# A change to a kernel

A Trainium2 kernel in Tile for eight cores. Each change is traced through the code before it is run; then its result is given, and at the end why.

## The inputs

From the reference program:

~~~python
kernel_name = 'mk_cond_seq_d1_seqx_r2_8215a7'
~~~

The reference program's inputs, by name, type and shape, before any split over the cores:

~~~text
x: bfloat16 [4, 1024, 512]
cond_1024: bfloat16 [4, 512]
L0_cond_g1: bfloat16 [1]
L0_cond_g2: bfloat16 [1]
L0_cond_gq: bfloat16 [1]
L0_cond_gk: bfloat16 [1]
L0_cond_Wqkv: bfloat16 [1536, 512]
L0_cond_bqkv: bfloat16 [1536]
L0_cond_Wproj: bfloat16 [512, 512]
L0_cond_bproj: bfloat16 [512]
L0_cond_Wfc1: bfloat16 [2048, 512]
L0_cond_bfc1: bfloat16 [2048]
L0_cond_Wfc2: bfloat16 [512, 2048]
L0_cond_bfc2: bfloat16 [512]
L0_cond_Wada: bfloat16 [3072, 512]
L0_cond_bada: bfloat16 [3072]
~~~

## The kernel

This version passes the check below.

~~~python
from contextlib import ExitStack
import concourse.bass as bass
import concourse.tile as tile
from concourse import mybir
from concourse.libnrt import (
    get_dma_mask_from_physical,
    logical_to_physical_core_id,
    PhysicalAddress,
)
from concourse.masks import make_identity
BF = mybir.dt.bfloat16
F32 = mybir.dt.float32
AF = mybir.ActivationFunctionType
ALU = mybir.AluOpType
I32 = mybir.dt.int32
ET = mybir.EngineType
D = 512
HD = 32
DM = 2048
T = 1024
CH = 256
NCH = 2
GROUPS = [list(range(8))]
def input_shard_spec() -> dict[str, tuple]:
    eight = ("core_a", "core_b", "hbm")
    return {"L0_cond_Wfc1": (eight, None), "L0_cond_Wfc2": (None, eight)}
def _bits(mask):
    return bin(mask).count("1")
def kernel(tc: tile.TileContext, ins: dict, outs: list) -> None:
    nc = tc.nc
    out = outs[0]
    x = ins["x"]
    cond = ins["cond_1024"]
    W = {k[len("L0_cond_"):]: v for k, v in ins.items() if k.startswith("L0_cond_")}
    pid = nc.partition_id()
    hh = pid % 2
    bb = pid // 2
    consts = tc.sbuf_pool(name="consts", bufs=1)
    sb = tc.sbuf_pool(name="sb", bufs=2)
    ps_sc = tc.psum_pool(name="ps_sc", bufs=2)
    ps_av = tc.psum_pool(name="ps_av", bufs=1)
    ps_m = tc.psum_pool(name="ps_m", bufs=2)
    with consts as cp, sb as sp, ps_sc as psc, ps_av as pav, ps_m as pm, nc.allow_low_precision(
        reason="bf16 storage"
    ):
        out_own = cp.tile([128, 4, D], BF, name="out_own")
        out_all = cp.tile([128, 8, 4, D], BF, name="out_all")
        w1T = cp.tile([128, 8, 4, 256], BF, name="w1T")
        w2T = cp.tile([128, 8, 2, D], BF, name="w2T")
        o_recv = [cp.tile([128, 2, CH], BF, name=f"o_recv{c}") for c in range(NCH)]
        o_send = [cp.tile([128, 2, CH], BF, name=f"o_send{c}") for c in range(NCH)]
        _body(tc, nc, locals())
def _body(tc, nc, env):
    g = dict(env)
    (cp, sp, psc, pav, pm) = (g["cp"], g["sp"], g["psc"], g["pav"], g["pm"])
    x, cond, W, out = g["x"], g["cond"], g["W"], g["out"]
    pid, hh, bb = g["pid"], g["hh"], g["bb"]
    w1T, w2T, o_recv, o_send, out_own, out_all = (
        g["w1T"], g["w2T"], g["o_recv"], g["o_send"], g["out_own"], g["out_all"])
    stack = ExitStack()
    stack2 = ExitStack()
    cc = stack.enter_context(tc.collective(
        replica_groups=GROUPS, shared_outs=[w1T[:], w2T[:]] + [t[:] for t in o_recv],
        sems=2 + NCH))
    w_sem, ex_sem = cc.sems[:2], cc.sems[2:2 + NCH]
    warm = cp.tile([128, 8], F32, name="warm")
    nc.vector.memset(warm[:], 0.0)
    nc.scalar.activation(warm[:], warm[:], AF.Tanh)
    c_r = cp.tile([4, 128], BF, name="c_r")
    nc.sync.dma_start(
        out=c_r[:], in_=cond[bass.ds(bb, 1), :].rearrange("o (t p) -> (o t) p", p=128))
    c_b = cp.tile([128, D], BF, name="c_b")
    vec = cp.tile([128, 128], BF, name="vec")
    nc.vector.memset(vec[:], 0.0)
    gsc = cp.tile([1, 4], BF, name="gsc")
    xv = x.rearrange("b (h t) d -> (b h) t d", h=2)
    xn = [cp.tile([128, 4, D], BF, name=f"xn{i}") for i in range(2)]
    for i in range(2):
        nc.sync.dma_start(
            out=xn[0][:, 2 * i:2 * i + 2, :],
            in_=xv[bass.ds(pid, 1), 256 * i:256 * i + 256].rearrange("o (n p) d -> p (o n) d", p=128))
        if i == 0:
            nc.sync.dma_start(out=c_b[:], in_=cond[bass.ds(bb, 1), :].broadcast_to([128, D]))
    wada = [cp.tile([128, 8, D], BF, name="wada0"), cp.tile([128, 16, D], BF, name="wada1")]
    wadv = W["Wada"].rearrange("(t p) d -> p t d", p=128)
    nc.scalar.dma_start(out=wada[0][:, 4:8, :], in_=wadv[:, 4:8, :])
    nc.scalar.dma_start(out=wada[0][:, 0:4, :], in_=wadv[:, 0:4, :])
    nc.sync.dma_start(
        out=xn[1][:],
        in_=xv[bass.ds(bb * 2 + 1 - hh, 1)].rearrange("o (n p) d -> p (o n) d", p=128))
    wq = cp.tile([128, 6, D], BF, name="wq")
    wqv = W["Wqkv"].rearrange("(s h t p) d -> s h p t d", s=3, h=2, p=128)
    R_BADA, R_BQ, R_BPROJ, R_B1, R_B2 = 16, 40, 44, 48, 64
    rowsv = lambda a: a.rearrange("(t p) -> t p", p=128)
    bqv = W["bqkv"].rearrange("(s h t p) -> s h t p", s=3, h=2, p=128)
    ident = cp.tile([128, 128], BF, name="ident")
    make_identity(nc, ident[:])
    nc.gpsimd.dma_start(out=vec[R_BADA:R_BADA + 24, :], in_=rowsv(W["bada"]))
    for i, k in enumerate(("g1", "g2", "gq", "gk")):
        nc.gpsimd.dma_start(out=gsc[0:1, i:i + 1], in_=W[k].rearrange("(o a) -> o a", o=1))
    nc.gpsimd.dma_start(out=vec[R_BPROJ:R_BPROJ + 4, :], in_=rowsv(W["bproj"]))
    nc.gpsimd.dma_start(out=vec[R_B1:R_B1 + 16, :], in_=rowsv(W["bfc1"]))
    nc.gpsimd.dma_start(out=vec[R_B2:R_B2 + 4, :], in_=rowsv(W["bfc2"]))
    for s in range(2):
        nc.scalar.dma_start(
            out=vec[R_BQ + 2 * s:R_BQ + 2 * s + 2, :],
            in_=bqv[s][bass.ds(hh, 1)].rearrange("o t p -> (o t) p"))
    for s in (1, 0, 2):
        nc.sync.dma_start(
            out=wq[:, 2 * s:2 * s + 2, :],
            in_=wqv[s][bass.ds(hh, 1)].rearrange("o p t d -> p (o t) d"))
    bv_b = cp.tile([128, 256], BF, name="bv_b")
    nc.scalar.dma_start(
        out=bv_b[:],
        in_=bqv[2][bass.ds(hh, 1)].rearrange("o t p -> o (t p)").broadcast_to([128, 256]))
    w1n = cp.tile([128, 2, D], BF, name="w1n")
    w2n = cp.tile([128, 4, 256], BF, name="w2n")
    nc.sync.dma_start(out=w1n[:], in_=W["Wfc1"].rearrange("(t p) d -> p t d", p=128))
    nc.sync.dma_start(out=w2n[:], in_=W["Wfc2"].rearrange("(t p) f -> p t f", p=128))
    nc.sync.dma_start(out=wada[1][:], in_=wadv[:, 8:24, :])
    wpn = cp.tile([128, 4, D], BF, name="wpn")
    wpv = W["Wproj"].rearrange("(t p) (h i) -> h p t i", p=128, h=2)
    nc.sync.dma_start(
        out=wpn[:, :, 0:256], in_=wpv[bass.ds(hh, 1)].rearrange("o p t i -> p (o t) i"))
    nc.sync.dma_start(
        out=wpn[:, :, 256:512], in_=wpv[bass.ds(1 - hh, 1)].rearrange("o p t i -> p (o t) i"))
    ones = cp.tile([128, 128], BF, name="ones")
    nc.vector.memset(ones[:], 1.0)
    blk = cp.tile([128, 4], BF, name="blk")
    nc.vector.memset(blk[:], 0.0)
    for r in range(4):
        nc.vector.memset(blk[32 * r:32 * r + 32, r:r + 1], 1.0)
    mhalf = cp.tile([128, 64], F32, name="mhalf")
    nc.vector.memset(mhalf[:], -0.5)
    wz = cp.tile([128, 512], BF, name="wz")
    nc.vector.memset(wz[:], 0.0)
    wps = pav.tile([128, 512], F32, name="wps", tag="po")
    for i in range(16):
        nc.tensor.matmul(wps[:], wz[:, 0:128], wz[:], start=True, stop=True)
    def big_ps(name, shape, dt):
        return psc.tile(shape, dt, name=name, tag="sc")
    def mis_ps(name, shape, dt):
        return pm.tile(shape, dt, name=name, tag="m")
    pc = mis_ps("pc", [128, 4], BF)
    nc.tensor.transpose(pc[:], c_r[:], ident[0:4, 0:4])
    cT = cp.tile([128, 4], F32, name="cT")
    nc.vector.tensor_copy(cT[:], pc[:])
    thT = cp.tile([128, 4], F32, name="thT")
    nc.scalar.activation(thT[:], cT[:], AF.Tanh, scale=0.5)
    nc.vector.tensor_scalar(thT[:], thT[:], 0.5, 0.5, ALU.mult, ALU.add)
    silT = cp.tile([128, 4], BF, name="silT")
    nc.vector.tensor_tensor(silT[:], thT[:], cT[:], ALU.mult)
    sil = cp.tile([128, D], F32, name="sil")
    nc.scalar.activation(sil[:], c_b[:], AF.Tanh, scale=0.5)
    nc.scalar.preload_act_table(AF.Sqrt)
    ada = cp.tile([128, 24], F32, name="ada")
    wadT = cp.tile([128, 2, 4, 512], BF, name="wadT", tag="hT")
    pada = pav.tile([128, 8], F32, name="pada", tag="psu")
    for hf in (1, 0):
        for d2 in range(2):
            pt = mis_ps("pt_wa", [128, 2, 512], BF)
            for e in range(2):
                for t in range(4):
                    dt = 2 * d2 + e
                    nc.tensor.transpose(
                        pt[:, e, t * 128:t * 128 + 128],
                        wada[0][:, 4 * hf + t, dt * 128:dt * 128 + 128], ident[:])
            if d2 == 0:
                nc.vector.tensor_copy(wadT[:, hf, 0:2, :], pt[:])
            else:
                nc.scalar.copy(wadT[:, hf, 2:4, :], pt[:])
        for t in range(4):
            for dt in range(4):
                nc.tensor.matmul(
                    pada[:, 4 * hf + t:4 * hf + t + 1], wadT[:, hf, dt, t * 128:t * 128 + 128],
                    silT[:, dt:dt + 1], start=dt == 0, stop=dt == 3)
    def ada_rows(js):
        for j in js:
            jk = sp.tile([128, D], BF, name="jk")
            nc.vector.scalar_tensor_tensor(
                jk[:], wada[1][:, j - 8, :], 1.0, sil[:], ALU.mult, ALU.mult,
                accum_out=ada[:, j:j + 1])
    ssx = cp.tile([128, 8], F32, name="ssx")
    rsx = cp.tile([128, 8], F32, name="rsx")
    dg = cp.tile([128, 8, 128], BF, name="dg")
    for h in range(2):
        sl = slice(4 * h, 4 * h + 4)
        for i in range(4 * h, 4 * h + 4):
            junk = sp.tile([128, D], BF, name="junk")
            xi = xn[i // 4][:, i % 4, :]
            if i % 4 == 3:
                nc.vector.scalar_tensor_tensor(
                    junk[:], xi, 1.0, xi, ALU.mult, ALU.mult, accum_out=ssx[:, i:i + 1])
            else:
                nc.scalar.activation(junk[:], xi, AF.Square, accum_out=ssx[:, i:i + 1])
        nc.scalar.activation(rsx[:, sl], ssx[:, sl], AF.Sqrt)
        nc.vector.tensor_scalar(rsx[:, sl], rsx[:, sl], 1e-12, None, ALU.max)
        nc.vector.reciprocal(rsx[:, sl], rsx[:, sl])
        for i in range(4 * h, 4 * h + 4):
            nc.vector.tensor_scalar(dg[:, i, :], ident[:], rsx[:, i:i + 1], None, ALU.mult)
    pv = mis_ps("pv", [128, 128], BF)
    nc.tensor.transpose(pv[:], vec[:], ident[:])
    vT = cp.tile([128, 128], F32, name="vT")
    nc.vector.tensor_copy(vT[:], pv[:])
    pg = mis_ps("pg", [128, 4], F32)
    nc.tensor.matmul(pg[:], ones[0:1, :], gsc[0:1, :], start=True, stop=True)
    gS = cp.tile([128, 4], F32, name="gS")
    nc.vector.tensor_copy(gS[:], pg[:])
    c_k = cp.tile([128, 1], F32, name="c_k")
    nc.vector.tensor_scalar(
        c_k[:], gS[:, 2:3], gS[:, 3:4], float(HD) ** 0.5, ALU.mult, ALU.mult)
    rD = float(D) ** 0.5
    sc1 = cp.tile([128, 4], F32, name="sc1")
    sc2 = cp.tile([128, 4], F32, name="sc2")
    def scales(s_t, off, gi):
        nc.vector.tensor_scalar(s_t[:], ada[:, off:off + 4], 1.0, rD, ALU.add, ALU.mult)
        nc.vector.tensor_scalar(s_t[:], s_t[:], gS[:, gi:gi + 1], None, ALU.mult)
    nc.vector.tensor_tensor(ada[:, 0:8], pada[:], vT[:, R_BADA:R_BADA + 8], ALU.add)
    scales(sc1, 4, 0)
    sh1 = ada[:, 0:4]
    wqT = cp.tile([128, 4, 768], BF, name="wqT")
    for dt in range(4):
        pt = mis_ps("pt_wq", [128, 768], BF)
        for j in (2, 3, 0, 1, 4, 5):
            nc.tensor.transpose(
                pt[:, 128 * j:128 * j + 128], wq[:, j, dt * 128:dt * 128 + 128], ident[:])
        if dt % 2 == 0:
            nc.vector.tensor_copy(wqT[:, dt, :], pt[:])
        else:
            nc.scalar.copy(wqT[:, dt, :], pt[:])
    hT = cp.tile([128, 4, T], BF, name="hT", tag="hT")
    for h in range(2):
        for d2 in range(2):
            if h == 0:
                pt = big_ps("pt_h", [128, 2, 512], F32)
                pts_ = [pt[:, 0], pt[:, 1]]
            elif d2 == 0:
                pts_ = [pav.tile([128, 512], F32, name="pt_h2", tag=t_)[:] for t_ in ("po", "psu")]
            else:
                pts_ = [mis_ps("pt_h3", [128, 512], F32)[:] for _ in range(2)]
            for e in range(2):
                dt = 2 * d2 + e
                for i in range(4):
                    nc.tensor.matmul(
                        pts_[e][:, i * 128:i * 128 + 128], xn[h][:, i, dt * 128:dt * 128 + 128],
                        dg[:, 4 * h + i, :], start=True, stop=True)
                if dt % 2 == 0:
                    nc.vector.tensor_scalar(
                        hT[:, dt, h * 512:h * 512 + 512], pts_[e], sc1[:, dt:dt + 1],
                        sh1[:, dt:dt + 1], ALU.mult, ALU.add)
                else:
                    nc.scalar.activation(
                        hT[:, dt, h * 512:h * 512 + 512], pts_[e], AF.Identity,
                        bias=sh1[:, dt:dt + 1], scale=sc1[:, dt:dt + 1])
    qkT = {}
    raw = {}
    sqs = {}
    pool_ins = []
    rnbs = {}
    v_sb = cp.tile([128, 8, 256], BF, name="v_sb")
    def rsqrt(dst, src, w):
        t = sp.tile([128, 64], F32, name="nt")[:, 0:w]
        nc.vector.tensor_scalar(
            t.bitcast(I32), src.bitcast(I32), 1, None, ALU.logical_shift_right)
        nc.vector.tensor_scalar(
            dst.bitcast(I32), t.bitcast(I32), -1, 0x5F3759DF, ALU.mult, ALU.add)
        for _ in range(3):
            nc.vector.tensor_tensor(t, dst, dst, ALU.mult)
            nc.vector.scalar_tensor_tensor(t, t, -0.5, src, ALU.mult, ALU.mult)
            nc.vector.scalar_tensor_tensor(dst, t, 1.5, dst, ALU.add, ALU.mult)
    def qk_mm(gr, s, h, mk):
        if h == 0:
            raw[s, gr] = cp.tile([128, T], BF, name=f"raw{s}{gr}", tag=f"raw{s}")
        pq = mk("pq", [128, 512], F32)
        for dt in range(4):
            nc.tensor.matmul(
                pq[:], wqT[:, dt, 256 * s + 128 * gr:256 * s + 128 * gr + 128],
                hT[:, dt, h * 512:h * 512 + 512], start=dt == 0, stop=dt == 3)
        bcol = vT[:, R_BQ + 2 * s + gr:R_BQ + 2 * s + gr + 1]
        sq = sp.tile([128, 512], BF, name="sq", bufs=4)
        rsl = raw[s, gr][:, h * 512:h * 512 + 512]
        if gr == 0:
            nc.scalar.activation(sq[:], pq[:], AF.Square, bias=bcol)
        nc.vector.tensor_scalar(rsl, pq[:], bcol, None, ALU.add)
        if gr == 1:
            pool_ins.append(nc.gpsimd.tensor_tensor(sq[:], rsl, rsl, ALU.mult))
        sqs[s, gr, h] = sq
    def qk_ss(gr):
        pss = mis_ps("pss", [128, 2, 8, 4], F32)
        for s in (1, 0):
            for i in range(8):
                nc.tensor.matmul(
                    pss[:, s, i, :], sqs[s, gr, i // 4][:, (i % 4) * 128:(i % 4) * 128 + 128],
                    blk[:], start=True, stop=True)
        ssq = cp.tile([128, 64], F32, name="ssq", tag="ssq")
        rn = cp.tile([128, 64], F32, name="rn", tag="rn")
        pssf = pss[:].rearrange("p s a b -> p (s a b)")
        if gr == 0:
            nc.scalar.activation(rn[:], pssf, AF.Sqrt)
            nc.vector.tensor_scalar(rn[:], rn[:], 1e-12, None, ALU.max)
            nc.vector.reciprocal(rn[:], rn[:])
        else:
            nc.vector.tensor_scalar(ssq[:], pssf, 1e-24, None, ALU.max)
            rsqrt(rn[:], ssq[:], 64)
        rnb = cp.tile([128, 2, 8, 4, HD], BF, name=f"rnb{gr}", tag="rnb")
        for s in (1, 0):
            dst = rnb[:, s].rearrange("p a b e -> p (a b) e")
            src = rn[:, 32 * s:32 * s + 32].unsqueeze(2).broadcast_to([128, 32, HD])
            if gr == 0 and s == 0:
                nc.scalar.copy(dst, src)
            else:
                nc.vector.tensor_copy(dst, src)
        rnbs[gr] = rnb
        for s in (0, 1):
            qkT[s, gr] = cp.tile([128, T], BF, name=f"qkT{s}{gr}")
    def qk_norm(gr, s, part, mk):
        tiles = [4 * part + i for i in range(4)] if s == 1 else [
            2 * part, 2 * part + 1, 4 + 2 * part, 5 + 2 * part]
        pb = mk("pb", [128, 2, 256], F32)
        for i, t in enumerate(tiles):
            nc.tensor.matmul(
                pb[:, i // 2, (i % 2) * 128:(i % 2) * 128 + 128],
                rnbs[gr][:, s, t].rearrange("p a e -> p (a e)"), ident[:], start=True, stop=True)
        view = lambda a: (
            a[:, part * 512:part * 512 + 512].rearrange("p (s t) -> p s t", s=2) if s == 1 else
            a[:].rearrange("p (s t) -> p s t", s=2)[:, :, part * CH:(part + 1) * CH])
        rsl, osl = view(raw[s, gr]), view(qkT[s, gr])
        if s == 1:
            return nc.vector.scalar_tensor_tensor(osl, rsl, c_k[:], pb[:], ALU.mult, ALU.mult)
        return nc.vector.tensor_tensor(osl, rsl, pb[:], ALU.mult)
    def v_part(i):
        pvv = mis_ps("pvv", [128, 2, 256], F32)
        for u in range(2):
            kt = 2 * i + u
            for dt in range(4):
                nc.tensor.matmul(
                    pvv[:, u, :], hT[:, dt, kt * 128:kt * 128 + 128], wqT[:, dt, 512:768],
                    start=dt == 0, stop=dt == 3 and i > 0)
            if i < 1:
                nc.tensor.matmul(
                    pvv[:, u, :], ones[0:1, :], bv_b[0:1, :], start=False, stop=True)
        if i < 1:
            nc.scalar.copy(v_sb[:, 2 * i:2 * i + 2, :], pvv[:])
        else:
            nc.vector.tensor_tensor(
                v_sb[:, 2 * i:2 * i + 2, :], pvv[:],
                bv_b[:].unsqueeze(1).broadcast_to([128, 2, 256]), ALU.add)
    incs = []
    def share(i):
        pt = mis_ps("pt_ws", [128, 1024], BF)
        for e in range(8):
            src = (w1n[:, e % 2, (e // 2) * 128:(e // 2) * 128 + 128] if i == 0 else
                   w2n[:, e % 4, (e // 4) * 128:(e // 4) * 128 + 128])
            nc.tensor.transpose(pt[:, e * 128:e * 128 + 128], src, ident[:])
        ws = cp.tile([128, 1024], BF, name=f"ws{i}")
        nc.vector.tensor_copy(ws[:], pt[:])
        dst = (w1T, w2T)[i]
        incs.append(cc.remote_dma_broadcast_einops(
            dst[:].rearrange("p r a b -> p r (a b)"), ws[:],
            remote_sem=w_sem[i], repeat="R p f -> S p R f"))
    pts = {}
    acc = {}
    oos = {}
    def scores(n):
        c, gr, kt = n // 16, n // 8 % 2, n % 8
        qT = qkT[0, gr][:].rearrange("p (s t) -> p s t", s=2)[:, :, c * CH:(c + 1) * CH]
        kT = qkT[1, gr]
        scs = []
        for u in range(2):
            sc = big_ps("sc", [128, 2, 2, CH], F32)
            for w in range(2):
                r = 2 * u + w
                nc.tensor.matmul(
                    sc[:, w], kT[32 * r:32 * r + 32, kt * 128:kt * 128 + 128],
                    qT[32 * r:32 * r + 32], start=True, stop=True)
            scs.append(sc)
        return scs
    def av(n):
        c, gr, kt = n // 16, n // 8 % 2, n % 8
        if kt == 0:
            acc[0] = pav.tile([128, 2, CH], F32, name="po")
            acc[1] = pav.tile([128, 2, CH], F32, name="psu")
        po, psu = acc[0], acc[1]
        for r in range(4):
            nc.tensor.matmul(
                po[32 * r:32 * r + 32], v_sb[:, kt, gr * 128 + 32 * r:gr * 128 + 32 * r + 32],
                pts[n, r // 2][:, r % 2], start=kt == 0, stop=kt == 7,
                tile_position=(0, 32 * r))
        for r in range(4):
            nc.tensor.matmul(
                psu[32 * r:32 * r + 32], ones[:, 0:32],
                pts[n, r // 2][:, r % 2], start=kt == 0, stop=kt == 7,
                tile_position=(0, 32 * r))
        if kt == 7:
            rs = sp.tile([128, 2, CH], F32, name="rs")
            nc.scalar.activation(rs[:], psu[:], AF.Ln)
            nc.scalar.activation(rs[:], rs[:], AF.Exp, scale=-1.0)
            nc.vector.tensor_tensor(o_send[c][:, gr, :], po[:, 1, :], rs[:, 1, :], ALU.mult)
            oo = cp.tile([128, CH], BF, name=f"oo{c}{gr}")
            nc.vector.tensor_tensor(oo[:], po[:, 0, :], rs[:, 0, :], ALU.mult)
            oos[c, gr] = oo
    def step(n):
        if n < 32:
            scs = scores(n)
            for u in range(2):
                pts[n, u] = sp.tile([128, 2, 2, CH], BF, name="pt", bufs=6)
            nc.scalar.activation(pts[n, 0][:], scs[0][:], AF.Exp)
        if n > 0:
            av(n - 1)
        if n < 32:
            nc.scalar.activation(pts[n, 1][:], scs[1][:], AF.Exp)
    def send(c):
        for arm in tc.SwitchCoreId([mybir.EngineType.Pool], n=128):
            pa_ = PhysicalAddress.from_phys(int(arm) ^ 1)
            mask = get_dma_mask_from_physical(int(arm), int(arm) ^ 1)
            cc.remote_dma(
                o_recv[c][:], o_send[c][:], remote_sem=ex_sem[c], pid=pa_.pnc,
                routing_id=pa_.rid, dma_engine_mask=mask)
    def recv(c):
        cc.wait_inc(ex_sem[c], 16, acquire=[o_recv[c][:]])
    gb1 = cp.tile([128, 4], F32, name="gb1")
    gb2 = cp.tile([128, 4], F32, name="gb2")
    gm2b = cp.tile([128, D], F32, name="gm2b")
    sh2 = ada[:, 12:16]
    gm1 = ada[:, 8:12]
    gm2 = ada[:, 20:24]
    def ada_bias(a, b):
        nc.vector.tensor_tensor(ada[:, a:b], ada[:, a:b], vT[:, R_BADA + a:R_BADA + b], ALU.add)
    def late_ada():
        ada_bias(12, 24)
        scales(sc2, 16, 1)
        nc.vector.tensor_tensor(gb2[:], gm2, vT[:, R_B2:R_B2 + 4], ALU.mult)
        gmb = cp.tile([128, 4], BF, name="gmb")
        nc.vector.tensor_copy(gmb[:], gm2)
        pb = mis_ps("pgm", [128, D], F32)
        for t in range(4):
            nc.tensor.matmul(
                pb[:, t * 128:t * 128 + 128], gmb[:, t:t + 1].broadcast_to([128, 128]), ident[:],
                start=True, stop=True)
        nc.vector.tensor_copy(gm2b[:], pb[:])
    wpT = cp.tile([128, 4, D], BF, name="wpT", tag="wq")
    xTb = cp.tile([128, 4, 512], BF, name="xTb", tag="xn1")
    def wp_part(it):
        pt = mis_ps("pt_wp", [128, 2, 512], BF)
        for e in range(2):
            for o in range(4):
                nc.tensor.transpose(
                    pt[:, e, o * 128:o * 128 + 128],
                    wpn[:, o, (2 * it + e) * 128:(2 * it + e) * 128 + 128], ident[:])
        return nc.vector.tensor_copy(wpT[:, 2 * it:2 * it + 2, :], pt[:])
    def x_part(dt):
        pt = mis_ps("pt_x", [128, 512], BF)
        for i in range(4):
            nc.tensor.transpose(
                pt[:, i * 128:i * 128 + 128], xn[0][:, i, dt * 128:dt * 128 + 128], ident[:])
        return nc.vector.tensor_scalar(xTb[:, dt, :], pt[:], gb1[:, dt:dt + 1], None, ALU.add)
    x2s, h2s, gls, us = {}, {}, {}, {}
    def proj(c, o, mk):
        rhs = [oos[c, 0][:], oos[c, 1][:], o_recv[c][:, 0, :], o_recv[c][:, 1, :]]
        if o == 0:
            x2s[c] = cp.tile([128, 4, CH], BF, name=f"x2{c}")
            x2s[c, 1] = cp.tile([128, 4, CH], BF, name=f"sq2{c}", tag="sq2")
        x2, sq2 = x2s[c], x2s[c, 1]
        pp = mk("pp", [128, CH], F32)
        for i in range(4):
            nc.tensor.matmul(
                pp[:], wpT[:, i, o * 128:o * 128 + 128], rhs[i], start=i == 0, stop=i == 3)
        nc.vector.scalar_tensor_tensor(
            x2[:, o, :], pp[:], gm1[:, o:o + 1], xTb[:, o, c * CH:c * CH + CH],
            ALU.mult, ALU.add)
        if c == 0:
            nc.gpsimd.tensor_tensor(sq2[:, o, :], x2[:, o, :], x2[:, o, :], ALU.mult)
        else:
            nc.scalar.activation(sq2[:, o, :], x2[:, o, :], AF.Square)
    rn2b = {}
    def norm2a(c, mk):
        sq2 = x2s[c, 1]
        p2 = mk("p2", [128, 2], F32)
        for i in range(2):
            for dt in range(4):
                nc.tensor.matmul(
                    p2[:, i:i + 1], sq2[:, dt, i * 128:i * 128 + 128], ones[:, 0:1],
                    start=dt == 0, stop=dt == 3)
        ss2 = cp.tile([128, 2], F32, name=f"ss2{c}")
        nc.vector.tensor_scalar(ss2[:], p2[:], 1e-24, None, ALU.max)
        rn2 = cp.tile([128, 2], F32, name=f"rn2{c}")
        rsqrt(rn2[:], ss2[:], 2)
        rn2b[c] = cp.tile([128, 2], BF, name=f"rn2b{c}")
        nc.vector.tensor_copy(rn2b[c][:], rn2[:])
    def norm2b(c, mk):
        x2 = x2s[c]
        pb2 = mk("pb2", [128, CH], F32)
        for i in range(2):
            nc.tensor.matmul(
                pb2[:, i * 128:i * 128 + 128], rn2b[c][:, i:i + 1].broadcast_to([128, 128]),
                ident[:], start=True, stop=True)
        h2 = cp.tile([128, 4, CH], BF, name=f"h2{c}", tag="h2")
        h2s[c] = h2
        for dt in range(4):
            nc.vector.scalar_tensor_tensor(
                h2[:, dt, :], x2[:, dt, :], sc2[:, dt:dt + 1], pb2[:], ALU.mult, ALU.mult)
            nc.vector.tensor_scalar(h2[:, dt, :], h2[:, dt, :], sh2[:, dt:dt + 1], None, ALU.add)
        for dt in range(4):
            nc.gpsimd.tensor_scalar(x2[:, dt, :], x2[:, dt, :], gb2[:, dt:dt + 1], None, ALU.add)
        if c == 0:
            ugl = cp.tile([128, 2, 16, CH], BF, name=f"ugl{c}", tag="wada1")
            us[c], gls[c] = ugl[:, 0], ugl[:, 1]
        else:
            gls[c] = cp.tile([128, 16, CH], BF, name=f"gl{c}", tag="wada0")[:]
    def fc1(c, f2, mk):
        pf = mk("pf", [128, 2, CH], F32)
        for f in (2 * f2, 2 * f2 + 1):
            for dt in range(4):
                nc.tensor.matmul(
                    pf[:, f % 2, :], w1T[:, f // 2, dt, (f % 2) * 128:(f % 2) * 128 + 128],
                    h2s[c][:, dt, :], start=dt == 0, stop=dt == 3)
            if c == 1:
                nc.scalar.activation(
                    gls[c][:, f, :], pf[:, f % 2, :], AF.Gelu_apprx_tanh,
                    bias=vT[:, R_B1 + f:R_B1 + f + 1])
        if c == 0:
            f = 2 * f2
            nc.vector.tensor_tensor(
                us[c][:, f:f + 2, :], pf[:],
                vT[:, R_B1 + f:R_B1 + f + 2].unsqueeze(2).broadcast_to([128, 2, CH]), ALU.add)
    def gelu(c):
        for q in range(4):
            nc.scalar.activation(
                gls[c][:, 4 * q:4 * q + 4, :], us[c][:, 4 * q:4 * q + 4, :], AF.Gelu_apprx_tanh)
    def fc2(c, i, mk):
        px = mis_ps("px", [128, D], BF)
        for dt in range(4):
            nc.tensor.transpose(
                px[:, dt * 128:dt * 128 + 128], x2s[c][:, dt, i * 128:i * 128 + 128], ident[:])
        pz = mk("pz", [128, D], F32)
        for f in range(16):
            nc.tensor.matmul(
                pz[:], gls[c][:, f, i * 128:i * 128 + 128], w2T[:, f // 2, f % 2, :],
                start=f == 0, stop=f == 15)
        zg = sp.tile([128, D], F32, name="zg")
        nc.vector.tensor_tensor(zg[:], pz[:], gm2b[:], ALU.mult)
        nc.vector.tensor_tensor(out_own[:, 2 * c + i, :], zg[:], px[:], ALU.add)
    outv = out.rearrange("b (h n p) d -> p (b h) n d", h=2, p=128)
    def gather(c, t0, nt, cc):
        out_sem = cc.sems
        sl = slice(t0, t0 + nt)
        for arm in tc.SwitchCoreId([mybir.EngineType.Pool], n=512):
            rank = arm.logical % 8
            me = int(arm) % 128
            dst = logical_to_physical_core_id(arm.logical - rank, arm.node_id_4)
            if rank:
                pa_ = PhysicalAddress.from_phys(dst, node_id=arm.node_id_4)
                cc.remote_dma(
                    out_all[:, rank, sl, :], out_own[:, sl, :], remote_sem=out_sem[c],
                    pid=pa_.pnc, routing_id=pa_.rid,
                    dma_engine_mask=get_dma_mask_from_physical(me, dst))
            else:
                n = sum(
                    _bits(get_dma_mask_from_physical(
                        logical_to_physical_core_id(arm.logical + r, arm.node_id_4), me))
                    for r in range(1, 8))
                cc.wait_inc(out_sem[c], n, acquire=[out_all[:]])
        nc.sync.dma_start(out=outv[:, 0, sl, :], in_=out_own[:, sl, :])
        for t in range(t0, t0 + nt):
            for i in range(2):
                rr = slice(1 + 4 * i, 5 + 3 * i)
                eng = nc.sync if c == 0 else (nc.sync, nc.scalar)[i]
                eng.dma_start(out=outv[:, rr, t, :], in_=out_all[:, rr, t, :])
    def memsets():
        with tc.issue_after(pool_ins[-1].ins):
            for r in range(1, 8):
                nc.gpsimd.memset(out_all[:, r], 0.0)
    def fill_gen():
        v_part(1)
        yield 1.05
        for s_ in (1, 0):
            for h in range(2):
                qk_mm(1, s_, h, mis_ps)
                yield 1.05
            if s_ == 1:
                v_part(2)
                yield 1.05
        qk_ss(1)
        yield 0.4
        v_part(3)
        yield 1.05
        for a, b in ((0, 0), (1, 0), (1, 1), (0, 1)):
            last = qk_norm(1, a, b, mis_ps)
            yield 0.27
        share(0)
        yield 0.55
        share(1)
        yield 0.55
        memsets()
        with tc.issue_after(last.ins):
            nc.vector.tensor_scalar(sil[:], sil[:], 0.5, 0.5, ALU.mult, ALU.add)
            nc.vector.tensor_tensor(sil[:], sil[:], c_b[:], ALU.mult)
            ada_rows(range(8, 12))
            ada_bias(8, 12)
            nc.vector.tensor_tensor(gb1[:], gm1, vT[:, R_BPROJ:R_BPROJ + 4], ALU.mult)
        for k in range(6):
            ins_ = wp_part(k) if k < 2 else x_part(k - 2)
            with tc.issue_after(ins_.ins):
                ada_rows((12 + 2 * k, 13 + 2 * k))
            yield 0.55 if k < 2 else 0.28
        late_ada()
        yield 0.3
        yield None
        for o in range(4):
            proj(0, o, mis_ps)
            yield 0.53
        yield 0.3
        norm2a(0, mis_ps)
        yield 0.3
        yield 0.7
        norm2b(0, mis_ps)
        yield 0.8
        yield 0.8
        for f2 in range(8):
            fc1(0, f2, mis_ps)
            yield 1.05
        yield None
    fg = fill_gen()
    credit = [0.0]
    def fill(us_):
        credit[0] += us_
        while credit[0] > 0:
            d = next(fg)
            if d is None:
                return False
            credit[0] -= d
        return True
    man = stack2.enter_context(tc.manual_schedule(engines={ET.PE, ET.Activation}))
    for s_ in (1, 0):
        for h in range(2):
            qk_mm(0, s_, h, (big_ps, mis_ps)[h])
    qk_ss(0)
    nc.scalar.preload_act_table_set("natural_log_exp_and_others")
    v_part(0)
    qk_norm(0, 0, 0, big_ps)
    qk_norm(0, 1, 0, big_ps)
    qk_norm(0, 1, 1, mis_ps)
    qk_norm(0, 0, 1, mis_ps)
    open_ = True
    for n in range(18):
        step(n)
        if open_:
            open_ = fill(1.25 if n < 8 else 0.7)
    while open_:
        open_ = fill(1.0)
    send(0)
    recv(0)
    for i, t in enumerate((w1T, w2T)):
        cc.wait_inc(w_sem[i], incs[i], acquire=[t[:]])
    credit[0] = 0.0
    open_ = True
    for n in range(18, 33):
        step(n)
        if n >= 20 and open_:
            open_ = fill(1.0)
    while open_:
        open_ = fill(1.0)
    send(1)
    gelu(0)
    fc2(0, 0, mis_ps)
    recv(1)
    for o in range(4):
        proj(1, o, big_ps)
    norm2a(1, big_ps)
    fc2(0, 1, mis_ps)
    norm2b(1, big_ps)
    stack.close()
    with tc.collective(replica_groups=GROUPS, shared_outs=[out_all[:]], sems=3) as cc2:
        cc2.wait_entry_barrier(synchronizes=[out_all[:]])
        gather(0, 0, 2, cc2)
        for f2 in range(8):
            fc1(1, f2, big_ps)
        fc2(1, 0, mis_ps)
        gather(1, 2, 1, cc2)
        fc2(1, 1, mis_ps)
        gather(2, 3, 1, cc2)
        stack2.close()
~~~

## The check

Each version is built for the chip and then run in the instruction-level simulator with its race detector on. The run must end, and the outputs must be finite and agree with the reference within bounds. A version can fail by a data race, a semaphore race, a deadlock, NaN or inf, wrong values, a read of memory that it has not written, or a refusal by the build. The simulator fills memory that was never written with NaN and refuses most reads of bytes that still belong to an earlier tile. Tile gives a tile its slot at its first write; tiles of one tag take their slots in the order in which the code first writes them, while other ready work may be reordered; a deadlock over slots is found when the kernel is built.

## Change 1, to the kernel above

~~~diff
--- before.py
+++ after.py
@@ -59,6 +59,7 @@
         g["w1T"], g["w2T"], g["o_recv"], g["o_send"], g["out_own"], g["out_all"])
     stack = ExitStack()
     stack2 = ExitStack()
+    stack2.enter_context(tc.manual_schedule(engines={ET.PE, ET.Activation}))
     cc = stack.enter_context(tc.collective(
         replica_groups=GROUPS, shared_outs=[w1T[:], w2T[:]] + [t[:] for t in o_recv],
         sems=2 + NCH))
@@ -135,7 +136,7 @@
     wz = cp.tile([128, 512], BF, name="wz")
     nc.vector.memset(wz[:], 0.0)
     wps = pav.tile([128, 512], F32, name="wps", tag="po")
-    for i in range(16):
+    for i in range(9):
         nc.tensor.matmul(wps[:], wz[:, 0:128], wz[:], start=True, stop=True)
     def big_ps(name, shape, dt):
         return psc.tile(shape, dt, name=name, tag="sc")
@@ -165,10 +166,7 @@
                     nc.tensor.transpose(
                         pt[:, e, t * 128:t * 128 + 128],
                         wada[0][:, 4 * hf + t, dt * 128:dt * 128 + 128], ident[:])
-            if d2 == 0:
-                nc.vector.tensor_copy(wadT[:, hf, 0:2, :], pt[:])
-            else:
-                nc.scalar.copy(wadT[:, hf, 2:4, :], pt[:])
+            nc.vector.tensor_copy(wadT[:, hf, 2 * d2:2 * d2 + 2, :], pt[:])
         for t in range(4):
             for dt in range(4):
                 nc.tensor.matmul(
@@ -188,7 +186,7 @@
         for i in range(4 * h, 4 * h + 4):
             junk = sp.tile([128, D], BF, name="junk")
             xi = xn[i // 4][:, i % 4, :]
-            if i % 4 == 3:
+            if i % 4 >= 2:
                 nc.vector.scalar_tensor_tensor(
                     junk[:], xi, 1.0, xi, ALU.mult, ALU.mult, accum_out=ssx[:, i:i + 1])
             else:
@@ -218,6 +216,9 @@
     nc.vector.tensor_tensor(ada[:, 0:8], pada[:], vT[:, R_BADA:R_BADA + 8], ALU.add)
     scales(sc1, 4, 0)
     sh1 = ada[:, 0:4]
+    wps = big_ps("wps2", [128, 512], F32)
+    for i in range(9):
+        nc.tensor.matmul(wps[:], wz[:, 0:128], wz[:], start=True, stop=True)
     wqT = cp.tile([128, 4, 768], BF, name="wqT")
     for dt in range(4):
         pt = mis_ps("pt_wq", [128, 768], BF)
@@ -353,11 +354,12 @@
                    w2n[:, e % 4, (e // 4) * 128:(e // 4) * 128 + 128])
             nc.tensor.transpose(pt[:, e * 128:e * 128 + 128], src, ident[:])
         ws = cp.tile([128, 1024], BF, name=f"ws{i}")
-        nc.vector.tensor_copy(ws[:], pt[:])
+        ins_ = nc.vector.tensor_copy(ws[:], pt[:])
         dst = (w1T, w2T)[i]
         incs.append(cc.remote_dma_broadcast_einops(
             dst[:].rearrange("p r a b -> p r (a b)"), ws[:],
             remote_sem=w_sem[i], repeat="R p f -> S p R f"))
+        return ins_
     pts = {}
     acc = {}
     oos = {}
@@ -453,7 +455,7 @@
         for i in range(4):
             nc.tensor.transpose(
                 pt[:, i * 128:i * 128 + 128], xn[0][:, i, dt * 128:dt * 128 + 128], ident[:])
-        return nc.vector.tensor_scalar(xTb[:, dt, :], pt[:], gb1[:, dt:dt + 1], None, ALU.add)
+        return nc.vector.tensor_copy(xTb[:, dt, :], pt[:])
     x2s, h2s, gls, us = {}, {}, {}, {}
     def proj(c, o, mk):
         rhs = [oos[c, 0][:], oos[c, 1][:], o_recv[c][:, 0, :], o_recv[c][:, 1, :]]
@@ -484,7 +486,7 @@
         ss2 = cp.tile([128, 2], F32, name=f"ss2{c}")
         nc.vector.tensor_scalar(ss2[:], p2[:], 1e-24, None, ALU.max)
         rn2 = cp.tile([128, 2], F32, name=f"rn2{c}")
-        rsqrt(rn2[:], ss2[:], 2)
+        nc.gpsimd.tensor_tensor(rn2[:], ss2[:], mhalf[:, 0:2], ALU.pow)
         rn2b[c] = cp.tile([128, 2], BF, name=f"rn2b{c}")
         nc.vector.tensor_copy(rn2b[c][:], rn2[:])
     def norm2b(c, mk):
@@ -570,96 +572,67 @@
         with tc.issue_after(pool_ins[-1].ins):
             for r in range(1, 8):
                 nc.gpsimd.memset(out_all[:, r], 0.0)
-    def fill_gen():
-        v_part(1)
-        yield 1.05
-        for s_ in (1, 0):
-            for h in range(2):
-                qk_mm(1, s_, h, mis_ps)
-                yield 1.05
-            if s_ == 1:
-                v_part(2)
-                yield 1.05
-        qk_ss(1)
-        yield 0.4
-        v_part(3)
-        yield 1.05
-        for a, b in ((0, 0), (1, 0), (1, 1), (0, 1)):
+    def rows(after, js):
+        with tc.issue_after(after.ins):
+            ada_rows(js)
+    def norms1():
+        for a, b in ((1, 0), (0, 0), (1, 1), (0, 1)):
             last = qk_norm(1, a, b, mis_ps)
-            yield 0.27
-        share(0)
-        yield 0.55
-        share(1)
-        yield 0.55
         memsets()
         with tc.issue_after(last.ins):
             nc.vector.tensor_scalar(sil[:], sil[:], 0.5, 0.5, ALU.mult, ALU.add)
             nc.vector.tensor_tensor(sil[:], sil[:], c_b[:], ALU.mult)
-            ada_rows(range(8, 12))
-            ada_bias(8, 12)
-            nc.vector.tensor_tensor(gb1[:], gm1, vT[:, R_BPROJ:R_BPROJ + 4], ALU.mult)
-        for k in range(6):
-            ins_ = wp_part(k) if k < 2 else x_part(k - 2)
-            with tc.issue_after(ins_.ins):
-                ada_rows((12 + 2 * k, 13 + 2 * k))
-            yield 0.55 if k < 2 else 0.28
-        late_ada()
-        yield 0.3
-        yield None
-        for o in range(4):
-            proj(0, o, mis_ps)
-            yield 0.53
-        yield 0.3
-        norm2a(0, mis_ps)
-        yield 0.3
-        yield 0.7
-        norm2b(0, mis_ps)
-        yield 0.8
-        yield 0.8
-        for f2 in range(8):
-            fc1(0, f2, mis_ps)
-            yield 1.05
-        yield None
-    fg = fill_gen()
-    credit = [0.0]
-    def fill(us_):
-        credit[0] += us_
-        while credit[0] > 0:
-            d = next(fg)
-            if d is None:
-                return False
-            credit[0] -= d
-        return True
-    man = stack2.enter_context(tc.manual_schedule(engines={ET.PE, ET.Activation}))
+    def late_gate():
+        ada_bias(8, 12)
+        nc.vector.tensor_tensor(gb1[:], gm1, vT[:, R_BPROJ:R_BPROJ + 4], ALU.mult)
+        for dt in range(4):
+            nc.gpsimd.tensor_scalar(xTb[:, dt, :], xTb[:, dt, :], gb1[:, dt:dt + 1], None, ALU.add)
+    sched = {
+        0: [lambda: v_part(1)],
+        1: [lambda: qk_mm(1, 1, 0, mis_ps)],
+        2: [lambda: qk_mm(1, 1, 1, mis_ps)],
+        3: [lambda: qk_mm(1, 0, 0, mis_ps)],
+        4: [lambda: qk_mm(1, 0, 1, mis_ps), lambda: v_part(2)],
+        5: [lambda: qk_ss(1)],
+        6: [lambda: v_part(3)],
+        7: [norms1],
+        8: [lambda: rows(share(0), (8, 9))],
+        9: [lambda: rows(share(1), (10, 11))],
+        10: [lambda: rows(wp_part(0), (12, 13)), late_gate],
+        11: [lambda: rows(wp_part(1), (14, 15))],
+        12: [lambda: rows(x_part(0), (16, 17))],
+        13: [lambda: rows(x_part(1), (18, 19))],
+        14: [lambda: rows(x_part(2), (20, 21))],
+        15: [lambda: rows(x_part(3), (22, 23))],
+        16: [late_ada],
+        20: [lambda: proj(0, 0, mis_ps), lambda: proj(0, 1, mis_ps)],
+        21: [lambda: proj(0, 2, mis_ps), lambda: proj(0, 3, mis_ps)],
+        22: [lambda: norm2a(0, mis_ps)],
+        23: [lambda: norm2b(0, mis_ps)],
+    }
+    for f2 in range(8):
+        sched[25 + f2] = [lambda f2=f2: fc1(0, f2, mis_ps)]
+    def steps(a, b):
+        for n in range(a, b):
+            step(n)
+            for fn in sched.get(n, []):
+                fn()
     for s_ in (1, 0):
         for h in range(2):
             qk_mm(0, s_, h, (big_ps, mis_ps)[h])
     qk_ss(0)
     nc.scalar.preload_act_table_set("natural_log_exp_and_others")
     v_part(0)
+    qk_norm(0, 1, 0, big_ps)
     qk_norm(0, 0, 0, big_ps)
-    qk_norm(0, 1, 0, big_ps)
     qk_norm(0, 1, 1, mis_ps)
     qk_norm(0, 0, 1, mis_ps)
-    open_ = True
-    for n in range(18):
-        step(n)
-        if open_:
-            open_ = fill(1.25 if n < 8 else 0.7)
-    while open_:
-        open_ = fill(1.0)
+    steps(0, 18)
     send(0)
     recv(0)
     for i, t in enumerate((w1T, w2T)):
         cc.wait_inc(w_sem[i], incs[i], acquire=[t[:]])
-    credit[0] = 0.0
-    open_ = True
-    for n in range(18, 33):
-        step(n)
-        if n >= 20 and open_:
-            open_ = fill(1.0)
-    while open_:
-        open_ = fill(1.0)
+    steps(18, 33)
     send(1)
     gelu(0)
     fc2(0, 0, mis_ps)
~~~

### Trace

1. The hunks in order.
- `stack2.enter_context(tc.manual_schedule(engines={ET.PE, ET.Activation}))` moves from before the first `qk_mm` to the top of `_body`.
- The warm-up matmuls on `wps` (PSUM tag "po") go from 16 to 9.
- Both `wadT` evacuations go to VectorE, with index `2 * d2:2 * d2 + 2`.
- `junk` squares with `i % 4 == 2` go from ScalarE to VectorE.
- `wps2` is added: tag "sc", [128,512] F32, nine matmuls.
- `share` returns its copy instruction.
- `x_part` changes from add-with-`gb1` to a plain copy into `xTb` (tag "xn1").
- `norm2a` uses `gpsimd.tensor_tensor(..., ALU.pow)` with `mhalf` in place of `rsqrt`.
- `fill_gen`/`fill` are replaced by the table `sched` with `rows`, `norms1`, `late_gate` and `steps`. The `qk_norm` order for (0,·) and (1,·) part 0 is swapped.

2. Manual order from the top. Does a PE or ScalarE instruction now sit ahead of something it needs?
- PE writes `wps`, `pc`, `pt_wa`, `pada`, `pv`, `pg`, `wps2`, `pt_wq`, `hT` inputs.
- `pada` matmuls read `silT`, which needs `thT` from ScalarE's second activation, which needs `cT` from `pc`. `pc` is earlier on PE.
- `hT` shares tag "hT" with `wadT`, whose last readers are the `pada` matmuls, earlier on PE.
- On ScalarE the first `Square` for h=1 needs only the `xn[1]` DMA and a `junk` slot. No cycle appears.

3. `wadT` on VectorE: d2=0 gives 0:2 and d2=1 gives 2:4, the same slices as before. VectorE may read a bf16 PSUM tile, and the destination is SBUF. Closed.

4. `junk` split: i=0,1 on ScalarE, 2,3 on VectorE, 4,5 on ScalarE, 6,7 on VectorE. `ssx` columns 0 to 7 are each written once by one of the branches, and the `Sqrt` over `ssx[:, sl]` follows all four. With two slots, i=4 waits for the VectorE square i=2, whose only data input is `xn[0]`. Closed.

5. `wps2`: [128,512] F32 is one bank, inside a "sc" slot already sized for two banks by `pt_h`. `wz` was memset. Each matmul is `start=True`, so no earlier bits matter. Nobody reads it, and the slot frees after PE's own last write. Closed.

6. `pow` on GpSimd: `rn2`, `ss2` and `mhalf[:, 0:2]` are all SBUF, F32, [128,2]. `mhalf` is memset to -0.5. `ss2` is at least 1e-24, so the power is finite. The PSUM operand `p2` is read by VectorE first, so GpSimd touches no PSUM. Closed.

7. The schedule's early half. `av(n-1)` runs in `step(n)`.
- kt=2 is read at step 3 and needs `v_part(1)`, placed after step 0.
- kt=4 is read at step 5; `v_part(2)` follows step 4.
- kt=6 is read at step 7; `v_part(3)` follows step 6.
- `scores(8)` reads `qkT[·,1]`, written by `norms1` after step 7. Its inputs `rnbs[1]` come from `qk_ss(1)` after step 5, and all four `sqs` of group 1 are made at steps 1 to 4.
- `raw` for group 1 reuses the slots of group 0, whose readers are the `qk_norm(0, ...)` calls before `steps(0, 18)`. Closed.

8. The ada rows. `norms1` finishes `sil` at n=7. Rows 8 and 9 are at n=8, and 10 and 11 at n=9. `late_gate` at n=10 runs `ada_bias(8, 12)` after all four. Rows 12 to 23 run at n=10 to 15, and `late_ada` at n=16 comes after them. `gb1` is written in `late_gate` from `gm1` and `vT`, both present. Closed.

9. `xTb`. Question: who writes `xTb[:, dt, :]` before `late_gate` reads it? The new lines are
`nc.gpsimd.tensor_scalar(xTb[:, dt, :], xTb[:, dt, :], gb1[:, dt:dt + 1], None, ALU.add)` for dt 0 to 3, called from
`10: [lambda: rows(wp_part(0), (12, 13)), late_gate]`.
The writers are `x_part(0)` to `x_part(3)`, placed at
`12: [lambda: rows(x_part(0), (16, 17))]` through `15: [lambda: rows(x_part(3), (22, 23))]`.
`steps` runs `step(n)` and then the list for n, so by n=10 the functions called are those of n=0 to 10. None of them writes `xTb`: `wp_part` writes `wpT`, and `share` writes `ws`. Its creation line `xTb = cp.tile([128, 4, 512], BF, name="xTb", tag="xn1")` writes nothing.

10. Could reordering save it? Dependencies follow the traced order. The GpSimd op is traced first, so the copy in `x_part(dt)` is a later write that must wait for the GpSimd read and write. The op cannot legally move behind that copy. Manual scheduling covers PE and ScalarE only, so it does not swap them either.

11. What bytes does the read find? Tag "xn1" is the default tag of `xn[1]`, with one buffer in `consts`. `xn[1]` held the other half's `x`, read by the `hT` matmuls and the squares. The first write of `xTb` is now the GpSimd instruction itself, and its input is the same slice, which nothing has written as `xTb`. The bytes still belong to the earlier tile, so the check's rule refuses the read. This holds on all eight cores and on every schedule.

12. Were the read allowed, `x_part` would then overwrite `xTb` by `tensor_copy` with no `gb1`, so `proj` would add x without `gm1 * bproj`. That is a second fault, in values, met later than the read.

13. Remaining places. `proj` at n=20 and 21 follows `recv(0)`. `norm2b` at n=23 allocates `ugl` on tag "wada1", whose last reader `ada_rows((22, 23))` is at n=15. `fc1(0, ·)` occupies n=25 to 32, inside `steps(18, 33)`, and `w1T` has been waited for by `cc.wait_inc(w_sem[i], incs[i], ...)`. `gelu(0)` comes after all eight. No slot cycle appears here.

14. Weighing. The certain, first-met fault is the read of `xTb` in `late_gate`, two steps ahead of its first producer. The lost `gb1` bias comes behind it. Nothing found points to a deadlock or a build refusal on operands; a builder check for a tile read before any write would be the same fault caught earlier. The forecast is a read of memory not written under that tile.

Verdict before the run: it reads memory that it has not written, or goes out of bounds (chance of passing: 3 in 100).

### Result

The version read memory that it had not written, or went out of bounds.

~~~text
concourse.bass_interp.WorkerFailure: Worker process crashed during simulation: 8 (exit code 1)
Worker 8 raised RuntimeError: Attempt to read data for sbuf tensor xTb_429 (id: 62) accessed memory that's potentially conflicting with
- xn1_139 (line 78, id: 20)
~~~

## Trying a fix

Steps 9 to 11 hold: `xTb_429` (id 62) is read by `late_gate` at n=10, while the bytes of its tag "xn1" slot still belong to `xn1_139` (id 20). The four writers `x_part` run at n=12 to 15, so the gate must follow them and precede `proj` at n=20.

~~~diff
--- before.py
+++ after.py
@@ -599,5 +599,5 @@
         8: [lambda: rows(share(0), (8, 9))],
         9: [lambda: rows(share(1), (10, 11))],
-        10: [lambda: rows(wp_part(0), (12, 13)), late_gate],
+        10: [lambda: rows(wp_part(0), (12, 13))],
         11: [lambda: rows(wp_part(1), (14, 15))],
         12: [lambda: rows(x_part(0), (16, 17))],
@@ -605,5 +605,5 @@
         14: [lambda: rows(x_part(2), (20, 21))],
         15: [lambda: rows(x_part(3), (22, 23))],
-        16: [late_ada],
+        16: [late_gate, late_ada],
         20: [lambda: proj(0, 0, mis_ps), lambda: proj(0, 1, mis_ps)],
         21: [lambda: proj(0, 2, mis_ps), lambda: proj(0, 3, mis_ps)],
~~~

At n=16 all four slices of `xTb` have been copied, so the GpSimd add reads its own tile and leaves `gb1` in it before `proj`. Rows 8 to 11 are done by n=9, and nothing between reads `gm1` or `gb1`. No tile or slot is added. The remaining risk is a second fault hidden behind the early stop, for instance in the `pow` on GpSimd. Chance of passing: 88 in 100.

The patched version passed the check.

The run confirms that the patched order is enough in the simulator; it was not run on a chip. It cures the fault, as each add now follows its copy, and the split onto GpSimd stays. The place n=16 is one choice: each slice's add could follow its own `x_part(dt)`. `ada_bias(8, 12)` and the `gb1` product move along too, though they could have stayed at n=10; that early place is given up.

## Why change 1 failed

The deciding rule is the check's refusal to read bytes that still belong to an earlier tile; which access counts as earlier comes from the order in which the code is traced. In the passing kernel `x_part` added `gb1` while making the first write of `xTb`, so no separate update could precede it.

By the code a chip would be harmed (not run): the later copies would overwrite the early sums, and `proj` would use x without `gb1`, wrong wherever `gb1` is nonzero.

The trace in hindsight. The forecast was right, and for the right cause. Steps 9 and 11 decided it and hold, provided that step 9's "None of them writes `xTb`" is read with `late_gate` itself left out: its add does write `xTb`, as step 11 says. Step 12's lost `gb1` is sound reading but no run showed it; the move to 16 removes it. The passing run also settles, for the simulator, the doubts of steps 2 to 8 and 13, since the patched version keeps those edits, apart from the place of `late_gate` that step 8 mentions.

To carry over. When a fused first write is split into a copy and a later in-place update, on the same engine or another, check that in trace order each update comes after the copy of the bytes that it updates, whether or not the tile reuses another tile's tag.
